# A change to a kernel

A Trainium2 kernel in raw Bass. Each change is traced through the code before it is run; then its result is given, and at the end why.

## The inputs

The reference program's inputs, by name, type and shape:

~~~text
x: float32 [32, 128, 128]
ctx_2048: float32 [32, 128, 256]
mask_BxS2_fk1: float32 [32, 128]
L0_xattn_W_src: float32 [256, 256]
L0_xattn_b_src: float32 [256]
L0_xattn_W_tgt: float32 [128, 128]
L0_xattn_b_tgt: float32 [128]
L0_xattn_W_out: float32 [128, 256]
L0_xattn_b_out: float32 [128]
L0_ffn_gate_w: float32 [8, 128]
L0_ffn_gate_b: float32 [8]
L0_ffn_w0: float32 [8, 256, 128]
L0_ffn_b0: float32 [8, 256]
L0_ffn_w1: float32 [8, 256, 128]
L0_ffn_b1: float32 [8, 256]
L0_ffn_w2: float32 [8, 128, 256]
L0_ffn_b2: float32 [8, 128]
~~~

## The kernel

This version passes the check below. Parts that the changes do not touch are left out, as marked.

~~~python
from contextlib import ExitStack
import concourse.bass as bass
from concourse import mybir
F32 = mybir.dt.float32
BF16 = mybir.dt.bfloat16
I32 = mybir.dt.int32
ALU = mybir.AluOpType
ACT = mybir.ActivationFunctionType
AX_X = mybir.AxisListType.X
P = 128
B, T, D, DS = 32, 128, 128, 256
HEADS, HD = 8, 16
HALF = HEADS // 2
E, H, TOPK = 8, 256, 2
EPS = 1e-5
FAR = -1.0e30
GROUPS = ((0, 19), (19, 13))
GB = max(size for _, size in GROUPS)
GTILES = [size * T * TOPK // P + E - 1 for _, size in GROUPS]
GT = max(GTILES)
TILES = sum(GTILES)
RC = D + 2
NOWHERE = 1 << 20
U = 4
R = 8
ROUTE = 20
SEND = ROUTE + 6
COMBINE = 7
AHEAD = 6
TURNS_SENT = -(-(TOPK * GROUPS[1][1] - AHEAD) // R)
assert GTILES[0] < (COMBINE - 1) * R and COMBINE * R + 2 + GROUPS[0][1] <= TILES
assert ROUTE % U == 0 and ROUTE - 2 >= GROUPS[0][1] - 1 and ROUTE + 7 < B
PAIRS = [(lo, min(lo + 2, GROUPS[0][1])) for lo in range(0, GROUPS[0][1], 2)]
SUMS = 4
LAST = [(lo, min(lo + 4, B)) for lo in range(GROUPS[1][0], B, 4)]
X_PIECES = (0, 2, 8, 16, B)
MASK_PIECES = (0, U, 3 * U, B)
WK, WV, WQ, WO, WG = 0, 2 * D, 4 * D, 5 * D, 7 * D
W_COLS = 7 * D + E
X0, XB0, X2 = 0, H, H + H // P
XB2 = X2 + 2 * D
X1 = XB2 + D // 2
XB1, X_COLS = X1 + H, X1 + H + H // P
C_IDENT, C_TRI, C_PATT, C_SEL = 0, P, 2 * P, 2 * P + HALF
C_REV, C_TILE = C_SEL + HEADS, C_SEL + HEADS + E
C_COLS = C_TILE + GT
BV, BO = 0, D
BIASES = 2 + E
def need(engine, sem, count):
    if not isinstance(count, int) or count > 0:
        engine.wait_ge(sem, count)
def live(b):
    return not isinstance(b, int) or 0 <= b < B
def stand(engine, waits_over):
    engine.sem_inc(waits_over, 1)
def upto(count):
    return min(count, B) if isinstance(count, int) else count
def build(nc, x, ctxT, w_attn, cols, mask, mask_row, gate_b, biases, w02, w1, consts, ids, out):
    with ExitStack() as stack:
        def sb(name, shape, dt=F32):
            return stack.enter_context(nc.sbuf_tensor(name, shape, dt))
        def sem(name):
            return stack.enter_context(nc.semaphore(name))
        xres = sb("xres", [P, B, D])
        rows = sb("rows", [P, B, TOPK, RC])
        ctx = sb("ctx", [P, 4, 2, T])
        wat = sb("wat", [P, W_COLS])
        ew = sb("ew", [P, E * X_COLS])
        bias3 = sb("bias3", [P, 2 * D], BF16)
        bias_f = sb("bias_f", [BIASES, D])
# ... lines 71 to 78 left out
        con = sb("con", [P, C_COLS])
        idsb = sb("idsb", [P, B * TOPK], I32)
        ident_b = sb("ident_b", [P, P], BF16)
        tri_b = sb("tri_b", [P, P], BF16)
        ones_b = sb("ones_b", [P, P], BF16)
        sel_b = sb("sel_b", [P, HEADS, P], BF16)
        onesf = sb("onesf", [P, E * GB])
        mhalf = sb("mhalf", [P, 1])
        warm = sb("warm", [P, 1])
# ... lines 88 to 113 left out
        logits = sb("logits", [P, B, E])
        top = sb("top", [P, 2, GB])
        first = sb("first", [P, 2, GB])
        eqs = sb("eqs", [P, GB, E])
        hot = sb("hot", [P, 2, GB, E])
        lower = sb("lower", [P, GB, E])
        gap = sb("gap", [P, GB])
        gexp = sb("gexp", [P, GB])
        gden = sb("gden", [P, GB])
        picked = sb("picked", [P, E * GB])
        running = sb("running", [P, E * GB])
        rowsum = sb("rowsum", [P, E])
        rowsum_b = sb("rowsum_b", [P, E], BF16)
        rowinc = sb("rowinc", [P, E])
        counts = sb("counts", [P, 2 * E])
        place = sb("place", [P, E])
        cnt_i = sb("cnt_i", [P, E], I32)
        tiles_f = sb("tiles_f", [P, E])
        tiles_inc = sb("tiles_inc", [P, E])
        posn = sb("posn", [P, E * GB])
        prod = sb("prod", [P, GB, E])
        dest_f = sb("dest_f", [P, 2, GB])
        dest_i = sb("dest_i", [P, 2, B], I32)
        tcmp = sb("tcmp", [P, GT, E])
        texp = sb("texp", [P, GT])
        tile_column = sb("tile_column", [P, TILES], I32)
        xs = sb("xs", [P, R, RC])
        exT = sb("exT", [P, 2, P])
        wbuf = sb("wbuf", [P, 4, X_COLS])
        silu = sb("silu", [P, 2, 2, P])
        hidT = sb("hidT", [P, 2, 2, P])
        ys = sb("ys", [P, R, D])
        yb = sb("yb", [P, SUMS, 2, TOPK * D])
        sorted_rows = nc.dram_tensor("sorted_rows", (TILES * P, RC), F32, kind="Internal").ap()
        expert_out = nc.dram_tensor("expert_out", (B * T * TOPK, D), F32, kind="Internal").ap()
        bank = [stack.enter_context(nc.psum_tensor(f"bank{i}", [P, 512], F32)) for i in range(8)]
        BK_XT, BK_KQ, BK_MAX, BK_SC, BK_PV, BK_TAIL = 0, 1, 2, 4, 6, 7
# ... lines 151 to 155 left out
        ld_mask = [sem(f"ld_mask{i}") for i in range(3)]
        ld_ew = sem("ld_ew")
        ld_ctx = [sem(f"ld_ctx{i}") for i in range(4)]
        blanked = sem("blanked")
        filled_later = sem("filled_later")
        bias_rows, bias_rows_e = sem("bias_rows"), sem("bias_rows_experts")
        waits_over = sem("waits_over")
        filled, filled_half = sem("gpsimd_filled"), sem("vector_filled")
# ... lines 164 to 179 left out
        act_kq, act_rows = sem("act_kq_bf16"), sem("act_rows")
        route = sem("route_step")
        gap_ready, gexp_ready = sem("gap_ready"), sem("gexp_ready")
        counts_in, counted, counts_read, routed = (sem(k) for k in ("counts_in", "counted", "counts_read", "routed"))
        sent = [sem(f"rows_sent{g}") for g in range(len(GROUPS))]
        ld_xs = [sem(f"ld_tile{i}") for i in range(R)]
        y_sent = [sem(f"y_sent{i}") for i in range(R)]
        pe_T, pe_H1, pe_H0, pe_Y = (sem(f"pe_{k}") for k in ("tile_transposed", "hidden1", "hidden0", "y"))
        act_exT, act_silu, act_y = (sem(f"act_{k}") for k in ("exT", "silu", "y"))
        dve_hid, dve_w = sem("dve_hid"), sem("dve_w")
# ... lines 190 to 194 left out
        def landing(lo, hi):
            at = GROUPS[1][0] * TOPK * RC
            flat = rows[:].rearrange("p b k c -> p (b k c)")[:, at:at + GROUPS[1][1] * TOPK * D]
            return flat.rearrange("p (b c) -> p b c", c=TOPK * D)[:, lo - GROUPS[1][0]:hi - GROUPS[1][0], :]
        def expert(engine, i):
            return engine.value_load(tile_column[0:1, bass.ds(i, 1)], min_val=0, max_val=(E - 1) * X_COLS)
        def loop_steps(engine, step, lo, hi):
            with engine.Fori(lo // U, hi // U) as q:
                base = engine.snap(q * U)
                for u in range(U):
                    step(base + u, u)
        def run_attention(engine, step, after=None):
            for n in range(-4, U):
                step(n, n % U)
                if after:
                    after(n)
            loop_steps(engine, step, U, ROUTE)
            for n in range(ROUTE, B + 3):
                step(n, n % U)
                if after:
                    after(n)
        @block.sync
        def _(sp):
            def load_x(i):
                lo, hi = X_PIECES[i:i + 2]
                sp.dma_start(xres[:, lo:hi, :], x[lo:hi].rearrange("b t d -> t b d")).then_inc(ld_x[i], 16)
            def load_mask(i):
                lo, hi = (b * T for b in MASK_PIECES[i:i + 2])
                sp.dma_start(maskr[:, lo:hi], mask_row[lo:hi].partition_broadcast(P)).then_inc(ld_mask[i], 16)
            load_x(0)
            sp.dma_start(wat[:], w_attn).then_inc(ld_w, 16)
            def step(n, u):
                b = n + 4
                if live(b):
                    need(sp, pe_c, b - 3)
                    sp.dma_start(ctx[:, u], ctxT[bass.ds(b, 1)].rearrange("b p c s -> p (b c) s")).then_inc(
                        ld_ctx[u], 16)
            for n in range(-4, 0):
# ... lines 233 to 255 left out
            for k in range(3):
                sp.dma_start(experts[k:k + 1, :, XB2:X1].bitcast(BF16), bias_p[2:BIASES, k, :]).then_inc(
                    bias_rows_e, 16)
            sp.dma_start(experts[:, :, X0:XB2], w02).then_inc(ld_ew, 16)
            sp.dma_start(experts[:, :, X1:X_COLS], w1).then_inc(ld_ew, 16)
            loop_steps(sp, step, 4, B - 4)
            def load_tile(i, r, q):
                need(sp, y_sent[r], 16 * q)
                sp.dma_start(xs[:, r, :], sorted_rows[bass.ds(i * P, P), :]).then_inc(ld_xs[r], 16)
            pairs = expert_out.rearrange("(b t k) d -> b t (k d)", b=B, k=TOPK)
            def load_pair(m):
                need(sp, dve_out, m - SUMS + 1)
                lo, hi = PAIRS[m]
                sp.dma_start(yb[:, m % SUMS, 0:hi - lo, :], pairs[lo:hi].rearrange("b t c -> t b c")).then_inc(
                    ld_yb[m % SUMS], 16)
            def load_tiles(lo, hi, combining=False):
                i = lo
                while i < hi:
# ... lines 274 to 278 left out
                    else:
# ... lines 280 to 282 left out
                        i = hi // R * R
            sp.wait_ge(sent[0], 16 * TOPK * GROUPS[0][1])
            sp.wait_ge(blanked, 16)
            for i in range(R):
                load_tile(i, i, 0)
            load_tiles(R, GTILES[0])
            sp.wait_ge(sent[1], 16 * TOPK * GROUPS[1][1])
            load_tiles(GTILES[0], COMBINE * R)
            for r in range(R):
# ... lines 292 to 298 left out
        def _(act):
            def load_mask(i):
                lo, hi = (b * T for b in MASK_PIECES[i:i + 2])
                act.dma_start(maskr[:, lo:hi], mask_row[lo:hi].partition_broadcast(P)).then_inc(ld_mask[i], 16)
# ... lines 303 to 308 left out
            def step(n, u):
                if live(n):
                    p = u % 2
                    for half, (scored, done) in enumerate(((pe_f0, act_exp0), (pe_f1, act_exp1))):
# ... lines 313 to 315 left out
                        nc.scalar.activation(
                            attn[:, p, HALF * half:HALF * half + HALF, :],
                            bank[BK_SC + half][:].rearrange("p (h t) -> p h t", h=HALF), ACT.Exp,
                            bias=keyb[:, bass.ds(n, 1)], scale=HD ** -0.5).then_inc(done, 1)
                        if half == 0:
                            transposed(n, u)
# ... lines 322 to 328 left out
                if live(n + 1):
# ... lines 330 to 333 left out
                    nc.scalar.activation(vaug[:, p, :, 0:HD],
                                         bank[BK_PV][:, 0:D].rearrange("p (h d) -> p h d", h=HEADS),
                                         ACT.Identity, scale=colsb[:, bass.ds(n + 3, 1)]).then_inc(act_v, 1)
                if live(n - 2):
                    p = u % 2
# ... lines 339 to 353 left out
            def transposed(n, u):
                if live(n + 2):
                    r = (u + 2) % 4
                    need(act, pe_a, n + 3)
                    need(act, pe_i, n - 1)
                    nc.scalar.copy(xnT[:, r, :], bank[BK_XT][:, 0:T]).then_inc(act_xnT, 1)
                if live(n - 2):
                    p = u % 2
                    need(act, pe_j, n - 1)
                    need(act, pe_k, n - 3)
                    nc.scalar.copy(x2T[:, p, :], bank[BK_TAIL][:, 0:T]).then_inc(act_x2T, 1)
            def weigh(g):
                act.wait_ge(gap_ready, g + 1)
                size = GROUPS[g][1]
                nc.scalar.activation(gexp[:, 0:size], gap[:, 0:size], ACT.Exp).then_inc(gexp_ready, 1)
            def after(n):
                if n == -1:
                    act.wait_ge(keyb_ready, 1)
                if n == U - 1:
                    act.dma_start(sorted_rows.rearrange("(i p) c -> p i c", p=P),
                                  blank[:].rearrange("p (i c) -> p i c", i=1).to_broadcast([P, TILES, RC])).then_inc(
                                      blanked, 16)
                if n == ROUTE + 2:
                    weigh(0)
            run_attention(act, step, after)
            def tile_T(i, p):
                need(act, pe_T, i + 1)
                need(act, pe_H0, i - 1)
                nc.scalar.copy(exT[:, p, :], bank[(BK_XT, BK_TAIL)[p]][:, 0:P]).then_inc(act_exT, 1)
            def tile_silu(i, p, w):
                need(act, pe_H1, i + 1)
                need(act, dve_hid, i - 1)
                for c in range(2):
                    last = nc.scalar.activation(silu[:, p, c, :], bank[BK_MAX + p][:, c * P:c * P + P], ACT.Silu,
                                                bias=wbuf[:, w, XB1 + c:XB1 + c + 1])
                last.then_inc(act_silu, 1)
            def tile_y(i, r, q):
                need(act, pe_Y, i + 1)
                need(act, y_sent[r], 16 * q)
                nc.scalar.activation(ys[:, r, :], bank[(BK_KQ, BK_PV)[r % 2]][:, 0:D], ACT.Identity,
                                     scale=xs[:, r, D + 1:D + 2]).then_inc(act_y, 1)
            def tile_step(i, r, q, qy):
                static = isinstance(i, int)
                if not static or i < TILES:
                    tile_silu(i, r % 2, r % 4)
                if not static or i >= 1:
                    tile_y(i - 1, (r - 1) % R, qy)
                if not static or i + 2 < TILES:
                    tile_T(i + 2, r % 2)
            def store(lo, hi):
                act.dma_start(out[lo:hi].rearrange("b t d -> t b d"), xres[:, lo:hi, :]).then_inc(st_out, 16)
# ... lines 405 to 426 left out
        def _(pool):
# ... lines 428 to 431 left out
            def after(n):
                if n == -4:
                    pool.wait_ge(ld_con, 16)
                    pool.wait_ge(ld_mask[0], 16)
                if n == 0:
                    pool.wait_ge(ld_mask[1], 16)
                if n == U - 1:
                    pool.wait_ge(ld_mask[2], 16)
            def rstd(done, v, agg, mv, ve, rs, c, r):
                need(pool, agg, c)
                stand(pool, waits_over)
                nc.gpsimd.tensor_scalar(ve[:, r:r + 1], mv[:, r, 1:2], EPS, None, ALU.add).then_inc(v, 1)
                need(pool, v, c)
                nc.gpsimd.tensor_tensor(rs[:, r:r + 1], ve[:, r:r + 1], mhalf[:], ALU.pow).then_inc(done, 1)
            patt = con[:, C_PATT:C_PATT + HALF].rearrange("p (j o) -> p j o", o=1).to_broadcast([P, HALF, T])
            def step(n, u):
# ... lines 448 to 450 left out
                if live(n + 3):
                    need(pool, dve_q, n + 2)
                    stand(pool, waits_over)
                    mrow = maskr[:, bass.ds((n + 3) * T, T)].rearrange("p (o t) -> p o t", o=1)
                    nc.gpsimd.tensor_tensor(headmask[:, (u + 1) % 2], mrow.to_broadcast([P, HALF, T]), patt,
                                            ALU.mult).then_inc(pool_hm, 1)
                if live(n - 1):
                    need(pool, dve_x2n, n - 4)
                    rstd(pool_rs2, pool_v2, dve_agg2, mv2, ve2, rs2, n, (u - 1) % 4)
            def send(g, b, k):
                nc.gpsimd.indirect_dma_start(
                    out=sorted_rows,
                    out_offset=bass.IndirectOffsetOnAxis(ap=dest_i[:, k, b:b + 1], axis=0),
                    in_=rows[:, b, k, :], in_offset=None,
                    bounds_check=TILES * P - 1, oob_is_err=False).then_inc(sent[g], 16)
            for n in range(-4, U):
                step(n, n % U)
                after(n)
                if n == -4:
                    nc.gpsimd.memset(experts[:, :, XB2:X1], 0.0).then_inc(filled_later, 1)
                    nc.gpsimd.memset(onesf[:], 1.0).then_inc(filled_later, 1)
                    nc.gpsimd.memset(blank[:], 0.0).then_inc(filled_later, 1)
                    pool.wait_ge(filled_later, 3)
                    nc.gpsimd.memset(blank[:, D:D + 1].bitcast(I32), NOWHERE).then_inc(filled_later, 1)
            loop_steps(pool, step, U, ROUTE)
            for n in range(ROUTE, SEND):
                step(n, n % U)
            waiting = [(b, k) for b in range(GROUPS[0][1]) for k in range(TOPK)]
            def send_some(count):
                for b, k in waiting[:count]:
                    send(0, b, k)
                del waiting[:count]
            pool.wait_ge(blanked, 16)
            pool.wait_ge(routed, 1)
            pool.wait_ge(act_rows, GROUPS[0][1])
            for n in range(SEND, B + 3):
                send_some(2 if live(n + 3) else 2)
                step(n, n % U)
                send_some(3 if live(n + 3) else 3)
            send_some(len(waiting))
            def send_y(i, r):
                need(pool, act_y, i + 1)
                stand(pool, waits_over)
                nc.gpsimd.indirect_dma_start(
                    out=expert_out,
                    out_offset=bass.IndirectOffsetOnAxis(ap=xs[:, r, D:D + 1].bitcast(I32), axis=0),
                    in_=ys[:, r, :], in_offset=None,
                    bounds_check=B * T * TOPK - 1, oob_is_err=False).then_inc(y_sent[r], 16)
            waiting = [(b, k) for b in range(GROUPS[1][0], B) for k in range(TOPK)]
            pool.wait_ge(act_rows, B)
            pool.wait_ge(routed, 2)
            for b, k in waiting[:AHEAD]:
                send(1, b, k)
            for i in range(TURNS_SENT * R):
                send_y(i, i % R)
                for b, k in waiting[AHEAD + i:AHEAD + i + 1]:
                    send(1, b, k)
            with pool.Fori(TURNS_SENT, TILES // R) as q:
                base = pool.snap(q * R)
                for r in range(R):
                    send_y(base + r, r)
            for i in range(TILES // R * R, TILES):
                send_y(i, i % R)
        @block.vector
        def _(dve):
            nc.vector.memset(kb[:, 0].bitcast(F32), 0.0).then_inc(filled_half, 1)
            def prepare():
                dve.wait_ge(ld_bias, 32)
                nc.vector.tensor_scalar(maskb[:], maskn[:], 0.0, FAR, ALU.is_equal, ALU.mult).then_inc(masked, 1)
                nc.vector.tensor_copy(bias_p[:, 0, :], bias_f[:]).then_inc(bias_split, 1)
                dve.wait_ge(bias_split, 1)
                nc.vector.tensor_tensor(bias_r[:, 0, :], bias_f[:], bias_p[:, 0, :], ALU.subtract).then_inc(bias_split, 1)
                dve.wait_ge(bias_split, 2)
                nc.vector.tensor_copy(bias_p[:, 1, :], bias_r[:, 0, :]).then_inc(bias_split, 1)
                dve.wait_ge(bias_split, 3)
                nc.vector.tensor_tensor(bias_r[:, 1, :], bias_r[:, 0, :], bias_p[:, 1, :], ALU.subtract).then_inc(
                    bias_split, 1)
                dve.wait_ge(bias_split, 4)
                nc.vector.tensor_copy(bias_p[:, 2, :], bias_r[:, 1, :]).then_inc(bias_split, 1)
                dve.wait_ge(ld_cols, 16)
                nc.vector.tensor_scalar(keyb[:], colsb[:, 2:2 + B], 0.0, FAR, ALU.is_equal, ALU.mult).then_inc(
                    keyb_ready, 1)
                dve.wait_ge(ld_con, 16)
                nc.vector.tensor_copy(ident_b[:], con[:, C_IDENT:C_IDENT + P]).then_inc(idents_ready, 1)
            def batch(b):
                return xres[:, bass.ds(b, 1), :].rearrange("p b d -> p (b d)")
            def stats(b, v, bn, st):
                stand(dve, waits_over)
                nc.vector.bn_stats(st[:, v % 2, :], batch(b)).then_inc(bn, 1)
            def aggregate(b, v, bn, agg, st, mv, used):
                need(dve, bn, b + 1)
                need(dve, used, b - 3)
                stand(dve, waits_over)
                nc.vector.bn_aggr(mv[:, v, :], st[:, v % 2, :]).then_inc(agg, 1)
            def step(n, u):
# ... lines 546 to 549 left out
                if live(n + 3):
                    need(dve, pool_rs1, n + 4)
                    need(dve, pe_a, n + 2)
                    nc.vector.tensor_scalar(xn[:, p1, :], batch(n + 3), mv1[:, s3, 0:1], rs1[:, s3:s3 + 1],
                                            ALU.subtract, ALU.mult).then_inc(dve_xn, 1)
                if live(n + 4):
                    stats(n + 4, s4, dve_bn1, st1)
                if isinstance(n, int):
                    between(n, 0)
                if live(n - 2):
                    need(dve, pe_k, n - 1)
                    nc.vector.tensor_tensor(logits[:, bass.ds(n - 2, 1), :].rearrange("p b e -> p (b e)"),
                                            bank[BK_TAIL][:, 0:E], gbias[:], ALU.add).then_inc(dve_logit, 1)
                if live(n + 1):
                    for half, scored in enumerate((pe_d0, pe_d1)):
# ... lines 565 to 575 left out
                if live(n - 1):
                    need(dve, pe_i, n)
                    nc.vector.tensor_tensor(batch(n - 1), bank[BK_TAIL][:, 0:D], batch(n - 1), ALU.add).then_inc(
                        dve_x1, 1)
                if live(n + 1):
                    need(dve, dve_mh, n + 2)
                    nc.vector.tensor_tensor(parts[:, :, 1, :], nm, parts[:, :, 0, :], ALU.subtract).then_inc(dve_mneg, 1)
                if live(n - 1):
                    need(dve, dve_x1, n)
# ... lines 585 to 591 left out
                if live(n + 2):
# ... lines 593 to 595 left out
                    for half in range(2):
                        s = slice(64 * half, 64 * half + 64)
                        last = nc.vector.scalar_tensor_tensor(
                            kz[s, p2, half, :], bank[BK_KQ][s, 0:T], colsb[s, 0:1],
                            maskr[s, bass.ds((n + 2) * T, T)], ALU.add, ALU.mult)
                    last.then_inc(dve_k, 1)
                    need(dve, pool_hm, n + 3)
                    q = bank[BK_KQ][:, T:2 * T].rearrange("p (o t) -> p o t", o=1).to_broadcast([P, HALF, T])
                    nc.vector.scalar_tensor_tensor(q4[:, p2], q, colsb[:, 1:2], headmask[:, p2], ALU.add,
                                                   ALU.mult).then_inc(dve_q, 1)
                if live(n - 1):
                    need(dve, pool_rs2, n)
                    need(dve, pe_j, n - 2)
                    need(dve, act_rows, n - 2)
                    nc.vector.tensor_scalar(x2n[:, p1, :], batch(n - 1), mv2[:, s_1, 0:1], rs2[:, s_1:s_1 + 1],
                                            ALU.subtract, ALU.mult).then_inc(dve_x2n, 1)
                if live(n + 2):
                    need(dve, dve_q, n + 3)
                    need(dve, pe_d1, n + 1)
                    nc.vector.tensor_copy(q4b[0:64, 0, p2], q4[0:64, p2]).then_inc(dve_qb, 1)
                if isinstance(n, int):
                    between(n, 1)
                pv = bank[BK_PV][:, 0:HEADS * (HD + 1)].rearrange("p (h d) -> p h d", h=HEADS)
                if live(n):
                    need(dve, pe_g, n + 1)
                    nc.vector.reciprocal(rsum[:, p, :], pv[:, :, HD]).then_inc(dve_rs, 1)
                    need(dve, dve_rs, n + 1)
                    need(dve, pe_h, n - 1)
                    nc.vector.tensor_tensor(upd[:, p, :].rearrange("p (h d) -> p h d", h=HEADS), pv[:, :, 0:HD],
                                            rsum[:, p, :].rearrange("p (h o) -> p h o", o=1).to_broadcast(
                                                [P, HEADS, HD]), ALU.mult).then_inc(dve_upd, 1)
            steps = [0]
            def link(instruction):
                steps[0] += 1
                instruction.then_inc(route, 1)
                dve.wait_ge(route, steps[0])
            def wide(ap, shape, where):
                return ap.rearrange(where, o=1).to_broadcast(shape)
            def of_group(g):
                lo, size = GROUPS[g]
                return slice(lo, lo + size), size
            def one_by_expert(shape):
                return con[:, C_REV:C_REV + E].rearrange("p (o e) -> p o e", o=1).to_broadcast(shape)
            def find(g, k):
                members, size = of_group(g)
                shape = [P, size, E]
                if k == 0:
                    dve.wait_ge(dve_logit, members.stop)
                src = lower[:, 0:size] if k else logits[:, members, :]
                eq, best = eqs[:, 0:size], top[:, k, 0:size]
                link(nc.vector.tensor_reduce(best, src, AX_X, ALU.max))
                link(nc.vector.tensor_tensor(eq, src, wide(best, shape, "p (b o) -> p b o"), ALU.is_equal))
                link(nc.vector.tensor_tensor(eq, eq, one_by_expert(shape), ALU.mult))
            def mark(g, k):
                members, size = of_group(g)
                shape = [P, size, E]
                which = first[:, k, 0:size]
                link(nc.vector.tensor_reduce(which, eqs[:, 0:size], AX_X, ALU.max))
                link(nc.vector.tensor_tensor(hot[:, k, 0:size], wide(which, shape, "p (b o) -> p b o"),
                                             one_by_expert(shape), ALU.is_equal))
                if k == 0:
                    link(nc.vector.scalar_tensor_tensor(lower[:, 0:size], hot[:, 0, 0:size], -3.0e38,
                                                        logits[:, members, :], ALU.mult, ALU.add))
            def tally(g):
                size = of_group(g)[1]
                nc.vector.tensor_tensor(gap[:, 0:size], top[:, 1, 0:size], top[:, 0, 0:size], ALU.subtract).then_inc(
                    gap_ready, 1)
                pk = picked[:, 0:E * size]
                link(nc.vector.tensor_tensor(pk.rearrange("p (e b) -> p b e", e=E), hot[:, 0, 0:size],
                                             hot[:, 1, 0:size], ALU.add))
                link(nc.vector.tensor_reduce(rowsum[:], pk.rearrange("p (e b) -> p e b", e=E), AX_X, ALU.add))
                nc.vector.tensor_copy(rowsum_b[:], rowsum[:]).then_inc(counts_in, 1)
            def number(g):
                size = of_group(g)[1]
                pk, run = picked[:, 0:E * size], running[:, 0:E * size]
                link(nc.vector.tensor_tensor_scan(run, onesf[:, 0:E * size], pk, 0.0, ALU.mult, ALU.add))
                link(nc.vector.tensor_tensor_scan(rowinc[:], onesf[:, 0:E], rowsum[:], 0.0, ALU.mult, ALU.add))
                link(nc.vector.tensor_tensor(run, run, pk, ALU.subtract))
                link(nc.vector.tensor_tensor(rowinc[:], rowinc[:], rowsum[:], ALU.subtract))
            def weights(g):
                members, size = of_group(g)
                dve.wait_ge(gexp_ready, g + 1)
                link(nc.vector.tensor_scalar(gden[:, 0:size], gexp[:, 0:size], 1.0, None, ALU.add))
                weight = rows[:, members, :, D + 1]
                link(nc.vector.reciprocal(weight[:, :, 0], gden[:, 0:size]))
                link(nc.vector.tensor_tensor(weight[:, :, 1], gexp[:, 0:size], weight[:, :, 0], ALU.mult))
            def whole_tiles(g, src):
                dve.wait_ge(counted, g + 1)
                nc.vector.tensor_copy(counts[:], src[:, 0:2 * E]).then_inc(counts_read, 1)
                dve.wait_ge(counts_read, g + 1)
                link(nc.vector.tensor_scalar(cnt_i[:], counts[:, E:2 * E], float(P - 1), None, ALU.add))
                link(nc.vector.tensor_scalar(cnt_i[:], cnt_i[:], P.bit_length() - 1, None, ALU.logical_shift_right))
                link(nc.vector.tensor_copy(tiles_f[:], cnt_i[:]))
                link(nc.vector.tensor_tensor_scan(tiles_inc[:], onesf[:, 0:E], tiles_f[:], 0.0, ALU.mult, ALU.add))
            def places(g):
                size = of_group(g)[1]
                link(nc.vector.tensor_tensor(place[:], tiles_inc[:], tiles_f[:], ALU.subtract))
                link(nc.vector.scalar_tensor_tensor(place[:], place[:], float(P), counts[:, 0:E], ALU.mult, ALU.add))
                link(nc.vector.tensor_tensor(place[:], place[:], rowinc[:], ALU.subtract))
                by_expert = (t[:, 0:E * size].rearrange("p (e b) -> p e b", e=E) for t in (posn, running))
                link(nc.vector.tensor_tensor(*by_expert, wide(place[:], [P, E, size], "p (e o) -> p e o"), ALU.add))
            def pick_rows(g, k):
                size = of_group(g)[1]
                pos = posn[:, 0:E * size].rearrange("p (e b) -> p b e", e=E)
                link(nc.vector.tensor_tensor(prod[:, 0:size], hot[:, k, 0:size], pos, ALU.mult))
                link(nc.vector.tensor_reduce(dest_f[:, k, 0:size], prod[:, 0:size], AX_X, ALU.add))
            def end_rows(g):
                members, size = of_group(g)
                nc.vector.tensor_scalar(dest_i[:, :, members], dest_f[:, :, 0:size], float(sum(GTILES[:g]) * P), None,
                                        ALU.add).then_inc(routed, 1)
            def table(g):
                tiles, first_tile = GTILES[g], sum(GTILES[:g])
                shape = [P, tiles, E]
                link(nc.vector.tensor_tensor(
                    tcmp[:, 0:tiles], tiles_inc[:].rearrange("p (o e) -> p o e", o=1).to_broadcast(shape),
                    wide(con[:, C_TILE:C_TILE + tiles], shape, "p (i o) -> p i o"), ALU.is_le))
                link(nc.vector.tensor_reduce(texp[:, 0:tiles], tcmp[:, 0:tiles], AX_X, ALU.add))
                link(nc.vector.tensor_scalar(tile_column[:, first_tile:first_tile + tiles], texp[:, 0:tiles],
                                             float(E - 1), float(X_COLS), ALU.min, ALU.mult))
            def between(n, late):
                at = (n - ROUTE, late)
                if at == (0, 1):
                    find(0, 0)
                if at == (1, 0):
                    mark(0, 0)
                if at == (1, 1):
                    find(0, 1)
                if at == (2, 0):
                    mark(0, 1)
                if at == (2, 1):
                    tally(0)
                if at == (3, 0):
                    number(0)
                if at == (3, 1):
                    weights(0)
                if at == (4, 0):
                    whole_tiles(0, bank[BK_KQ])
                if at == (4, 1):
                    places(0)
                if at == (5, 0):
                    pick_rows(0, 0)
                if at == (5, 1):
                    pick_rows(0, 1)
                    end_rows(0)
                if at == (6, 1):
                    table(0)
            def after(n):
                if n in (-4, -3):
                    half = n + 4
                    row = 64 - 64 * half
                    dve.wait_ge(filled, 2)
                    nc.vector.memset(q4b[row:row + 1, half], 1.0).then_inc(filled_half, 1)
                if n == -3:
                    prepare()
                    dve.wait_ge(ld_x[1], 16)
                    dve.wait_ge(filled, 8)
                    dve.wait_ge(ld_mask[0], 16)
                if n == -2:
                    nc.vector.tensor_copy(sel_b[:], con[:, C_SEL:C_SEL + HEADS].rearrange(
                        "p (j o) -> p j o", o=1).to_broadcast([P, HEADS, P])).then_inc(idents_ready, 1)
                if n == 1:
                    dve.wait_ge(ld_small, 32)
                    dve.wait_ge(ld_mask[1], 16)
                if n == U - 1:
                    nc.vector.tensor_copy(tri_b[:], con[:, C_TRI:C_TRI + P])
                    nc.vector.tensor_copy(rows[:, :, :, D:D + 1].rearrange("p b k o -> p (b k o)").bitcast(I32), idsb[:])
                    dve.wait_ge(ld_x[2], 16)
                    dve.wait_ge(ld_x[3], 16)
                    dve.wait_ge(ld_mask[2], 16)
                    dve.wait_ge(filled_later, 4)
            dve.wait_ge(ld_x[0], 16)
            run_attention(dve, step, after)
            for k in range(TOPK):
                find(1, k)
                mark(1, k)
            tally(1)
            number(1)
            weights(1)
            whole_tiles(1, bank[BK_MAX])
            places(1)
            for k in range(TOPK):
                pick_rows(1, k)
            end_rows(1)
            table(1)
            def tile_w(i, p, e):
                need(dve, pe_Y, i - 3)
                need(dve, dve_hid, i - 3)
                nc.vector.tensor_copy(wbuf[:, p, :], ew[:, bass.ds(e, X_COLS)]).then_inc(dve_w, 1)
            def tile_hid(i, p, w):
                need(dve, act_silu, i + 1)
                need(dve, pe_H0, i + 1)
                need(dve, pe_Y, i - 1)
                for c in range(2):
                    last = nc.vector.scalar_tensor_tensor(
                        hidT[:, p, c, :], bank[BK_SC + p][:, c * P:c * P + P], wbuf[:, w, XB0 + c:XB0 + c + 1],
                        silu[:, p, c, :], ALU.add, ALU.mult)
                last.then_inc(dve_hid, 1)
            def tile_step(i, r):
                more = not isinstance(i, int) or i + 2 < TILES
                e = expert(dve, i + 2) if more else None
                tile_hid(i, r % 2, r % 4)
                if more:
                    tile_w(i + 2, (r + 2) % 4, e)
            def combine(m, k):
                lo, hi = PAIRS[m]
                if k == 0:
                    dve.wait_ge(ld_yb[m % SUMS], 16 * (m // SUMS + 1))
                if k == 1:
                    dve.wait_ge(dve_y0, m + 1)
                nc.vector.tensor_tensor(xres[:, lo:hi, :], xres[:, lo:hi, :],
                                        yb[:, m % SUMS, 0:hi - lo, k * D:k * D + D], ALU.add).then_inc(
                                            (dve_y0, dve_out)[k], 1)
            dve.wait_ge(ld_ew, 32)
            dve.wait_ge(bias_rows_e, 48)
            for i in range(2):
                tile_w(i, i, expert(dve, i))
            for i in range(R):
                tile_step(i, i)
            with dve.Fori(1, COMBINE) as q:
                for r in range(R):
                    tile_step(q * R + r, r)
            for i in range(COMBINE * R, TILES):
                tile_step(i, i % R)
                m = (i - COMBINE * R) // 2 - 1
                if 0 <= m < len(PAIRS):
                    combine(m, i % 2)
            for i, (lo, hi) in enumerate(LAST):
                dve.wait_ge(ld_last[i], 16)
                for k in range(TOPK):
                    if k:
                        dve.wait_ge(dve_y0, len(PAIRS) + i + 1)
                    nc.vector.tensor_tensor(xres[:, lo:hi, :], xres[:, lo:hi, :],
                                            landing(lo, hi)[:, :, k * D:k * D + D], ALU.add).then_inc((dve_y0, dve_last)[k], 1)
        @block.tensor
        def _(pe):
            ident = con[:, C_IDENT:C_IDENT + P]
            def mm(o, lhsT, rhs, start=True, stop=True):
                return nc.tensor.matmul(o, lhsT, rhs, start=start, stop=stop)
            def step(n, u):
# ... lines 835 to 848 left out
                if isinstance(n, int) and n == ROUTE + 4:
                    pe.wait_ge(dve_q, n + 2)
                    count(0, bank[BK_KQ])
                if live(n - 2):
                    need(pe, act_x2T, n - 1)
                    mm(bank[BK_TAIL][:, 0:E], x2T[:, u % 2, :], wat[:, WG:WG + E]).then_inc(pe_k, 1)
                if live(n + 1):
# ... lines 856 to 859 left out
                    for half, done in enumerate((pe_d0, pe_d1)):
                        dst = bank[BK_MAX + half]
                        keys = kb[:, half, bass.ds(n + 1, 1), :].rearrange("p b s -> p (b s)")
                        for j in range(HALF):
# ... lines 864 to 869 left out
                if live(n + 1):
# ... lines 871 to 876 left out
                    for c in range(2):
                        mm(dst, ctx[:, r, c, :], wat[:, WV + D * c:WV + D * c + D], start=c == 0, stop=False)
                    mm(dst, ones_b[:], bias3[:, BV:BV + D], start=False).then_inc(pe_c, 1)
                if live(n - 1):
                    dst = bank[BK_TAIL][:, 0:D]
                    need(pe, act_updT, n)
                    mm(dst, updT[:, (u - 1) % 2, :], wat[:, WO + D:WO + 2 * D], stop=False)
                    mm(dst, xnT[:, (u - 1) % 4, :], wat[:, WO:WO + D], start=False, stop=False)
                    mm(dst, ones_b[:], bias3[:, BO:BO + D], start=False).then_inc(pe_i, 1)
                if live(n + 2):
                    r = (u + 2) % 4
# ... lines 888 to 890 left out
                    if isinstance(n, int) and n == ROUTE + 4:
                        pe.wait_ge(counts_read, 1)
                    for c in range(2):
                        mm(bank[BK_KQ][:, 0:T], wat[:, WK + D * c:WK + D * c + D], ctx[:, r, c, :], start=c == 0,
# ... lines 895 to 904 left out
            def ctx_loads(n, u, ahead):
                if isinstance(n, int):
                    return 16 * ((n + ahead) // 4 + 1)
                return (n - u) * 4 + 16 * ((u + ahead) // 4 + 1)
            def weighted(n, p, half):
                need(pe, (act_exp0, act_exp1)[half], n + 1)
                for h in range(HALF * half, HALF * half + HALF):
                    last = mm(bank[BK_PV][:, h * (HD + 1):(h + 1) * (HD + 1)], attn[:, p, h, :], vaug[:, p, h, :])
                if half == 1:
                    last.then_inc(pe_g, 1)
            def scores(n, u, half):
                p = u % 2
                dst = bank[BK_SC + half]
                if half == 0:
                    need(pe, dve_mT, n + 1)
                need(pe, (act_exp0, act_exp1)[half], n)
                mm(dst[:].rearrange("p (h t) -> p h t", h=HALF), kz[:, p, half, :], q4[:, p], stop=False)
                for j in range(HALF):
                    last = mm(dst[:, j * T:j * T + T], sel_b[:, HALF * half + j, :], mT[:, p, :], start=False, stop=j == HALF - 1)
                last.then_inc((pe_f0, pe_f1)[half], 1)
            def count(g, dst):
                pe.wait_ge(counts_in, g + 1)
                mm(dst[:, 0:E], tri_b[:], rowsum_b[:])
                mm(dst[:, E:2 * E], ones_b[:], rowsum_b[:]).then_inc(counted, 1)
            def after(n):
                if n == -3:
                    pe.wait_ge(ld_con, 16)
                    pe.wait_ge(ld_w, 16)
                if n == -2:
                    pe.wait_ge(filled, 8)
                    pe.wait_ge(filled_half, 3)
                    pe.wait_ge(mask_rows, 32)
                    pe.wait_ge(bias_rows, 48)
                    pe.wait_ge(idents_ready, 1)
                if n == -1:
                    pe.wait_ge(idents_ready, 2)
            run_attention(pe, step, after)
            def tile_T(i, r, q):
                need(pe, ld_xs[r], (q + 1) * 16)
                need(pe, act_exT, i - 1)
                nc.tensor.transpose(bank[(BK_XT, BK_TAIL)[r % 2]][:, 0:P], xs[:, r, 0:D], ident).then_inc(pe_T, 1)
            def tile_H(i, p, w):
                need(pe, act_exT, i + 1)
                need(pe, dve_w, i + 1)
                need(pe, act_silu, i - 1)
                for c in range(2):
                    last = mm(bank[BK_MAX + p][:, c * P:c * P + P], wbuf[:, w, X1 + c * P:X1 + c * P + P], exT[:, p, :])
                last.then_inc(pe_H1, 1)
                need(pe, dve_hid, i - 1)
                for c in range(2):
                    last = mm(bank[BK_SC + p][:, c * P:c * P + P], wbuf[:, w, X0 + c * P:X0 + c * P + P], exT[:, p, :])
                last.then_inc(pe_H0, 1)
            def tile_Y(i, p, w):
                need(pe, dve_hid, i + 1)
                need(pe, act_y, i - 1)
                dst = bank[(BK_KQ, BK_PV)[p]][:, 0:D]
                for c in range(2):
                    mm(dst, hidT[:, p, c, :], wbuf[:, w, X2 + c * D:X2 + c * D + D], start=c == 0, stop=False)
                mm(dst, ones_b[:], wbuf[:, w, XB2:X1].bitcast(BF16), start=False).then_inc(pe_Y, 1)
            def tile_step(i, r, q):
                static = isinstance(i, int)
                if not static or i < TILES:
                    tile_H(i, r % 2, r % 4)
                if not static or i >= 1:
                    tile_Y(i - 1, (r - 1) % 2, (r - 1) % 4)
                if not static or i + 2 < TILES:
                    tile_T(i + 2, (r + 2) % R, q if r < R - 2 else q + 1)
            count(1, bank[BK_MAX])
            pe.wait_ge(dve_logit, B)
            pe.wait_ge(dve_upd, B)
            tile_T(0, 0, 0)
            tile_T(1, 1, 0)
            for i in range(R):
                tile_step(i, i, 0)
            with pe.Fori(1, TILES // R) as q:
                for r in range(R):
                    tile_step(q * R + r, r, q)
            for i in range(TILES // R * R, TILES + 1):
                tile_step(i, i % R, i // R)
def kernel(**inputs):
    import numpy as np
    import concourse.bacc as bacc
    from concourse.bass_utils import run_bass_kernel_spmd
    def get(name):
        return np.asarray(inputs[name])
    def c(a):
        return np.ascontiguousarray(a)
    x, context, mask = get("x"), get("ctx_2048"), get("mask_BxS2_fk1")
    w_src, w_tgt, w_out = get("L0_xattn_W_src"), get("L0_xattn_W_tgt"), get("L0_xattn_W_out")
# ... lines 994 to 1010 left out
    consts[:, C_TILE:C_TILE + GT] = np.arange(GT)[None, :]
    token = (np.arange(B)[None, :, None] * T + p[:, None, None]) * TOPK + np.arange(TOPK)[None, None, :]
    arrays = {
        "x": c(x), "ctxT": ctxT, "w_attn": w_attn, "cols": cols, "mask": c(mask), "mask_row": c(mask.reshape(1, -1)[0]),
        "gate_b": c(get("L0_ffn_gate_b")), "biases": biases, "w02": c(np.concatenate([wx[0], w2], 2)), "w1": c(wx[1]), "consts": consts,
        "ids": c(token.reshape(P, B * TOPK).astype(np.int32)),
    }
    nc = bacc.Bacc("TRN2", target_bir_lowering=False, num_devices=1)
    handles = {k: nc.dram_tensor(k, v.shape, mybir.dt.from_np(v.dtype), kind="ExternalInput").ap()
               for k, v in arrays.items()}
    out = nc.dram_tensor("out", (B, T, D), F32, kind="ExternalOutput").ap()
# ... lines 1022 to 1025 left out
~~~

## The check

Each version is built for the chip and then run in the instruction-level simulator with its race detector on. The run must end, and the outputs must be finite and agree with the reference within bounds. A version can fail by a data race, a semaphore race, a deadlock, NaN or inf, wrong values, a read of memory that it has not written, or a refusal by the build. The simulator fills memory that was never written with NaN and refuses most reads of bytes that still belong to an earlier tile.

## Change 1, to the kernel above

~~~diff
--- before.py
+++ after.py
@@ -26,8 +26,8 @@
 ROUTE = 20
 SEND = ROUTE + 6
 COMBINE = 7
-AHEAD = 6
-TURNS_SENT = -(-(TOPK * GROUPS[1][1] - AHEAD) // R)
+AHEAD = 8
+TURNS_SENT = -(-2 * (TOPK * GROUPS[1][1] - AHEAD) // R)
 assert GTILES[0] < (COMBINE - 1) * R and COMBINE * R + 2 + GROUPS[0][1] <= TILES
 assert ROUTE % U == 0 and ROUTE - 2 >= GROUPS[0][1] - 1 and ROUTE + 7 < B
 PAIRS = [(lo, min(lo + 2, GROUPS[0][1])) for lo in range(0, GROUPS[0][1], 2)]
@@ -131,7 +131,7 @@
         tiles_f = sb("tiles_f", [P, E])
         tiles_inc = sb("tiles_inc", [P, E])
         posn = sb("posn", [P, E * GB])
-        prod = sb("prod", [P, GB, E])
+        prod = sb("prod", [P, TOPK, GB, E])
         dest_f = sb("dest_f", [P, 2, GB])
         dest_i = sb("dest_i", [P, 2, B], I32)
         tcmp = sb("tcmp", [P, GT, E])
@@ -503,8 +503,9 @@
                 send(1, b, k)
             for i in range(TURNS_SENT * R):
                 send_y(i, i % R)
-                for b, k in waiting[AHEAD + i:AHEAD + i + 1]:
-                    send(1, b, k)
+                if i % 2 == 0:
+                    for b, k in waiting[AHEAD + i // 2:AHEAD + i // 2 + 1]:
+                        send(1, b, k)
             with pool.Fori(TURNS_SENT, TILES // R) as q:
                 base = pool.snap(q * R)
                 for r in range(R):
@@ -625,10 +626,11 @@
                                             rsum[:, p, :].rearrange("p (h o) -> p h o", o=1).to_broadcast(
                                                 [P, HEADS, HD]), ALU.mult).then_inc(dve_upd, 1)
             steps = [0]
-            def link(instruction):
+            def link(instruction, wait=True):
                 steps[0] += 1
                 instruction.then_inc(route, 1)
-                dve.wait_ge(route, steps[0])
+                if wait:
+                    dve.wait_ge(route, steps[0])
             def wide(ap, shape, where):
                 return ap.rearrange(where, o=1).to_broadcast(shape)
             def of_group(g):
@@ -668,9 +670,9 @@
             def number(g):
                 size = of_group(g)[1]
                 pk, run = picked[:, 0:E * size], running[:, 0:E * size]
-                link(nc.vector.tensor_tensor_scan(run, onesf[:, 0:E * size], pk, 0.0, ALU.mult, ALU.add))
+                link(nc.vector.tensor_tensor_scan(run, onesf[:, 0:E * size], pk, 0.0, ALU.mult, ALU.add), wait=False)
                 link(nc.vector.tensor_tensor_scan(rowinc[:], onesf[:, 0:E], rowsum[:], 0.0, ALU.mult, ALU.add))
-                link(nc.vector.tensor_tensor(run, run, pk, ALU.subtract))
+                link(nc.vector.tensor_tensor(run, run, pk, ALU.subtract), wait=False)
                 link(nc.vector.tensor_tensor(rowinc[:], rowinc[:], rowsum[:], ALU.subtract))
             def weights(g):
                 members, size = of_group(g)
@@ -694,11 +696,12 @@
                 link(nc.vector.tensor_tensor(place[:], place[:], rowinc[:], ALU.subtract))
                 by_expert = (t[:, 0:E * size].rearrange("p (e b) -> p e b", e=E) for t in (posn, running))
                 link(nc.vector.tensor_tensor(*by_expert, wide(place[:], [P, E, size], "p (e o) -> p e o"), ALU.add))
-            def pick_rows(g, k):
+            def pick_rows(g):
                 size = of_group(g)[1]
-                pos = posn[:, 0:E * size].rearrange("p (e b) -> p b e", e=E)
-                link(nc.vector.tensor_tensor(prod[:, 0:size], hot[:, k, 0:size], pos, ALU.mult))
-                link(nc.vector.tensor_reduce(dest_f[:, k, 0:size], prod[:, 0:size], AX_X, ALU.add))
+                pos = posn[:, 0:E * size].rearrange("p (o e b) -> p o b e", e=E, o=1)
+                link(nc.vector.tensor_tensor(prod[:, :, 0:size], hot[:, :, 0:size],
+                                             pos.to_broadcast([P, TOPK, size, E]), ALU.mult))
+                link(nc.vector.tensor_reduce(dest_f[:, :, 0:size], prod[:, :, 0:size], AX_X, ALU.add))
             def end_rows(g):
                 members, size = of_group(g)
                 nc.vector.tensor_scalar(dest_i[:, :, members], dest_f[:, :, 0:size], float(sum(GTILES[:g]) * P), None,
@@ -733,12 +736,14 @@
                 if at == (4, 1):
                     places(0)
                 if at == (5, 0):
-                    pick_rows(0, 0)
+                    pick_rows(0)
+                    end_rows(0)
                 if at == (5, 1):
-                    pick_rows(0, 1)
-                    end_rows(0)
-                if at == (6, 1):
                     table(0)
+            def tile_w(i, p, e):
+                need(dve, pe_Y, i - 3)
+                need(dve, dve_hid, i - 3)
+                nc.vector.tensor_copy(wbuf[:, p, :], ew[:, bass.ds(e, X_COLS)]).then_inc(dve_w, 1)
             def after(n):
                 if n in (-4, -3):
                     half = n + 4
@@ -763,6 +768,11 @@
                     dve.wait_ge(ld_x[3], 16)
                     dve.wait_ge(ld_mask[2], 16)
                     dve.wait_ge(filled_later, 4)
+                if n == B:
+                    dve.wait_ge(ld_ew, 32)
+                    dve.wait_ge(bias_rows_e, 48)
+                    for i in range(2):
+                        tile_w(i, i, expert(dve, i))
             dve.wait_ge(ld_x[0], 16)
             run_attention(dve, step, after)
             for k in range(TOPK):
@@ -771,16 +781,11 @@
             tally(1)
             number(1)
             weights(1)
-            whole_tiles(1, bank[BK_MAX])
+            whole_tiles(1, bank[BK_PV])
             places(1)
-            for k in range(TOPK):
-                pick_rows(1, k)
+            pick_rows(1)
             end_rows(1)
             table(1)
-            def tile_w(i, p, e):
-                need(dve, pe_Y, i - 3)
-                need(dve, dve_hid, i - 3)
-                nc.vector.tensor_copy(wbuf[:, p, :], ew[:, bass.ds(e, X_COLS)]).then_inc(dve_w, 1)
             def tile_hid(i, p, w):
                 need(dve, act_silu, i + 1)
                 need(dve, pe_H0, i + 1)
@@ -805,10 +810,6 @@
                 nc.vector.tensor_tensor(xres[:, lo:hi, :], xres[:, lo:hi, :],
                                         yb[:, m % SUMS, 0:hi - lo, k * D:k * D + D], ALU.add).then_inc(
                                             (dve_y0, dve_out)[k], 1)
-            dve.wait_ge(ld_ew, 32)
-            dve.wait_ge(bias_rows_e, 48)
-            for i in range(2):
-                tile_w(i, i, expert(dve, i))
             for i in range(R):
                 tile_step(i, i)
             with dve.Fori(1, COMBINE) as q:
@@ -969,12 +970,14 @@
                     tile_Y(i - 1, (r - 1) % 2, (r - 1) % 4)
                 if not static or i + 2 < TILES:
                     tile_T(i + 2, (r + 2) % R, q if r < R - 2 else q + 1)
-            count(1, bank[BK_MAX])
             pe.wait_ge(dve_logit, B)
             pe.wait_ge(dve_upd, B)
+            count(1, bank[BK_PV])
             tile_T(0, 0, 0)
             tile_T(1, 1, 0)
             for i in range(R):
+                if i == 2:
+                    pe.wait_ge(counts_read, 2)
                 tile_step(i, i, 0)
             with pe.Fori(1, TILES // R) as q:
                 for r in range(R):
~~~

### Trace

1. Hunks in order.
 - `AHEAD` 6→8 and a new `TURNS_SENT`: Pool's order of `send(1, ..)` and `send_y`; semaphores `sent[1]`, `y_sent`, `act_y`.
 - `prod` gains a `TOPK` dimension.
 - The Pool loop sends a group-1 row only on even `i`.
 - `link(wait=False)` is used twice in `number`; semaphore `route`.
 - `pick_rows(g)` handles both k: `prod`, `hot`, `posn`, `dest_f`.
 - `end_rows(0)` moves to (5,0), `table(0)` to (5,1).
 - `tile_w` is defined earlier; tiles 0 and 1 are copied in `after(B)`: `wbuf`, `ew`, `tile_column`, `dve_w`, `ld_ew`, `bias_rows_e`.
 - Group 1 counts go to `bank[BK_PV]` (6) instead of bank 2. `count(1)` moves behind two waits, and PE waits `counts_read` 2 before step 2.

2. Pool arithmetic. GTILES = [19·2+7, 13·2+7] = [45, 33], so TILES = 78. `waiting` has 26 entries. `-(-2 * 18 // 8)`: -36 // 8 = -5, so TURNS_SENT = 5 and the static loop covers i = 0..39. First trips: i=0 sends entry 8, i=1 none, i=2 entry 9. Middle: i=18 sends entry 17. Last real one: i=34 sends entry 25; i=36 and 38 slice past the end and send nothing. All 26 are sent once, so `sent[1]` reaches 16·26 = 416, exactly what SP awaits. `Fori(5, 9)` covers 40..71 and the tail 72..77, so each tile has one `send_y`.

3. Can the slower sending deadlock? Entry 25 follows `send_y(34)`, which waits `act_y` 35. ACT gives that in step 35 after `tile_silu(35)`, which needs PE `tile_H(35)`. PE steps up to 35 transpose tiles up to 37. SP loads tiles 0..44 before `sp.wait_ge(sent[1], ..)`. `load_tile(44)` needs `y_sent[4]` = 80, satisfied by `send_y(36)`, and Pool reaches that without needing any group-1 tile. The first tile that needs `sent[1]` is 45, in PE step 43. The cycle stays open by 7 tiles. Part of `load_tiles` is left out; its printed calls bound it at 45.

4. Could the pair loads or `landing` overtake a late send? `landing` reuses `rows` of group 1, and SP's printed order has the full `sent[1]` wait before `load_tiles(GTILES[0], ..)` and what follows. All 26 reads of `rows` have then completed, since only the full count means the data landed (the Trainium skill, "DMA: Bandwidth & Descriptors").

5. `number`. Does the third instruction see a finished `run`? Scan 1 increments `route` to s+1 with no wait. Scan 2 increments to s+2, then `dve.wait_ge(route, s+2)`. That value needs both increments. Scan 2 reads `onesf` and `rowsum` and writes `rowinc`, none of it scan 1's output. Instruction 3 writes `run` unwaited, while instruction 4 touches only `rowinc` and `rowsum` and then waits s+4. `places` therefore reads a finished `run`. Every increment of `route` comes from this queue, so no wait is met by a substitute. All operands start at partition 0, so the hang rule over differing quadrants does not apply.

6. `pick_rows`. `posn[:, 0:E*size]` viewed as `p o b e` is [P,1,size,8] with e step `size` and b step 1; broadcast gives [P,2,size,8]. `hot[:, :, 0:size]` has steps 152, 8, 1 over [2,size,8], and `prod` likewise. The broadcast `posn` view leaves three free dimensions, unmergeable. Is that encodable? The Trainium skill on DVE scalar operands gives `s3s3d3_tt` as three 3-D patterns, and the partition comes separately, so three free pairs fit. Stride 0 on a source is an ordinary broadcast, as in `one_by_expert`. The reduce takes [P,2,size,8] to [P,2,size] over the innermost dimension. Values: `prod[k,b,e] = hot[k,b,e]*pos[e,b]`, same sums as before. Only bytes written by the multiply are read. The link waits between the two, and before `end_rows`. `prod` grows 608 bytes per partition; the total cannot be formed because declarations are left out.

7. Moved routing slots. (5,0) at n=25 runs the product, reduce and `end_rows(0)`; `places(0)` finished with a link at (4,1). `table(0)` at (5,1) reads `tiles_inc`, linked at (4,0), and `con`. Its last write, `tile_column[:, 0:45]`, is linked. `routed` 1 still follows `dest_f`. `dest_f` is next written in `pick_rows(1)`, many waited Vector instructions later.

8. `after(B)`, n=32, within `range(ROUTE, B + 3)`. `expert(dve, 0)` and `(dve, 1)` read columns 0 and 1, written by `table(0)` at n=25 and waited. `table(1)` later writes columns 45..77, disjoint. The removed block's waits (`ld_ew` 32, `bias_rows_e` 48) travel with the copies, so `ew` is complete. Could that wait hang? SP issues those loads before `loop_steps(sp, step, 4, B - 4)`, with no dependence on Vector's n=32. `need(dve, pe_Y, -3)` and -2 vanish. `dve_w` becomes 1, 2 early; `tile_w(2)` in step 0 makes 3, so PE's `i + 1` mapping is kept. The printed code shows no other user of `wbuf` during attention.

9. Early `dve_w` removes an accidental barrier: PE can now run `tile_H(0)` and `tile_H(1)` while Vector is still in group-1 routing. Which banks? H writes 2, 3 and 4, 5. With the old count in bank 2, `whole_tiles(1)` would have met H(0); the diff moves that count to bank 6. Attention's use of 2/3 ended before `dve_mT` 32, which PE waited for in `scores`. Banks 4/5 are read by ACT's exp, whose last increments PE waits for in `weighted`. `tile_silu` writes `silu`, with no earlier user in the printed code.

10. Bank 6. Writer before: `weighted` for batch 31. Readers: Vector's reciprocal and multiply, the latter increments `dve_upd` to 32 after `need(dve, dve_rs, ..)`. ACT's read for `vaug` precedes its exp of batch 31 on a strict FIFO queue, and PE's `weighted` follows that exp's semaphore. `pe.wait_ge(dve_upd, B)` now stands before `count(1, bank[BK_PV])`. Could a left-out transpose of `upd` use bank 6 with a later ACT read? PE waits `act_updT` before `pe_i`, and `dve_logit` 32 depends on that chain, so it too is over.
 The two matmuls of `count` each start a group and neither accumulates later, so the second clearing bits costs nothing.

11. After the count, bank 6 is next written by `tile_Y(1)`, in PE step 2 (`(r - 1) % 2` = 1). Step 1's `tile_Y(0)` uses bank 1, whose last count read is covered by `counts_read` 1, and which waits `dve_hid` 1 in any case. `pe.wait_ge(counts_read, 2)` precedes step 2, so Vector's read of columns 0:16 is finished. Transposes go to banks 0 and 7.

12. Deadlock around the moved count: `counts_in` 2 comes from `tally(1)`, which needs only `dve_logit` 32, made by PE's attention steps already issued. `weights(1)` needs ACT's `weigh(1)`; its place is left out. If it stood after `tile_T(0)`, that needs `pe_T` 1, behind `counts_in` 2, which precedes `weights(1)` on Vector. Even the first `tile_H` has its `dve_w` by then. No cycle appears.

13. Weighing: no fault found. The riskiest new access is PE's early work in banks 2, 4 and 6 beside Vector's group-1 routing; it is closed by moving the count from bank 2 to bank 6 and, for bank 6, by `pe.wait_ge(dve_upd, B)` before the count and `pe.wait_ge(counts_read, 2)` before step 2. What remains is builder acceptance of the three-free-dimension operands and any unseen use of `wbuf`. The forecast is a pass.

Verdict before the run: it passes the check (chance of passing: 86 in 100).

### Result

The version passed the check.

## Why change 1 passed

A near version failed with a data race:

~~~text
PsumBankConflict: PSUM bank conflict (core 0): PE WRITE(bank2) and the earlier DVE READ(bank2) both use PSUM bank 2, partitions 0-31, and nothing orders them: the earlier instruction is DVE instruction #684 and engine PE is only synchronized with DVE instructions through #676.
Prior Instruction I-3694 : DVE TensorCopy wait:S[counted]>=2 out=[dt.float32@counts_set:[[16, 128], [1, 16]]] in=[dt.float32@bank2_set:[[512, 128], [1, 16]]]  update:S[counts_read]++1
[cut]
~~~

From that version to this one:

~~~diff
--- before.py
+++ after.py
@@ -782,5 +782,5 @@
             number(1)
             weights(1)
-            whole_tiles(1, bank[BK_MAX])
+            whole_tiles(1, bank[BK_PV])
             places(1)
             pick_rows(1)
@@ -971,10 +971,12 @@
                 if not static or i + 2 < TILES:
                     tile_T(i + 2, (r + 2) % R, q if r < R - 2 else q + 1)
-            count(1, bank[BK_MAX])
             pe.wait_ge(dve_logit, B)
             pe.wait_ge(dve_upd, B)
+            count(1, bank[BK_PV])
             tile_T(0, 0, 0)
             tile_T(1, 1, 0)
             for i in range(R):
+                if i == 2:
+                    pe.wait_ge(counts_read, 2)
                 tile_step(i, i, 0)
             with pe.Fori(1, TILES // R) as q:
~~~

The easiest place to break is the early `tile_w(i, i, expert(dve, i))` in `after(B)`. Once `dve_w` reaches 1 there, `need(pe, dve_w, i + 1)` no longer holds `tile_H(0)` behind Vector's group 1 routing. `tile_H(0)` writes `bank[BK_MAX + p]`, which is bank 2.

In the near version the group 1 counts also stood in bank 2. The message pairs `counted` >= 2, the TensorCopy out of bank 2 (#684), with a PE write there. PE is synchronized only through #676. Counting back over one count copy, three links in `weights` and four in `number` makes #676 likely `tally(1)`'s copy, which increments `counts_in`.

In the kernel before the change, `tile_w(0)` came after `whole_tiles(1, bank[BK_MAX])` on Vector's queue, so the same wait protected the bank.

Here the count and its read use `bank[BK_PV]`. `pe.wait_ge(dve_upd, B)` now precedes the count, so attention's Vector reads of bank 6 are over. The next writer is `tile_Y(1)` in step 2, behind `pe.wait_ge(counts_read, 2)`. It was already ordered by `need(pe, dve_hid, i + 1)`, since the first `dve_hid` follows the count read.

The rule, from the message and the Trainium skill's PSUM page, is that two engines on one bank and quadrant need an order. The near version on a chip: not run.

The trace in hindsight. Steps 9 to 11 decided it. Step 9 named the very pair the near version reports, bank 2's count read against `tile_H(0)`, and steps 10 and 11 closed bank 6. The recount agrees: `TURNS_SENT` 5, 26 entries, last send at i = 34, 416, 608 bytes, 7 tiles. Step 13 credits `counts_read` 2, which suffices, though the `dve_hid` wait that step 11 cites for `tile_Y(0)` already orders step 2.

Steps 3 and 4 rested partly on the left-out part of `load_tiles`, steps 9 and 10 on unseen `dve_mT` and `upd` transpose lines, step 12 on the unseen place of `weigh(1)`. The pass settles for this check that the operands with three free dimensions are accepted and that early `wbuf` copies meet no conflict.

To carry over. When a semaphore's producer is moved earlier on its queue, list every bank that its waiter writes next and check whether older reads on the producer's queue were ordered only by the old position.
